# A change to a kernel

A Trainium2 kernel in raw Bass. Each change is traced through the code before it is run; then its result is given, and at the end why.

## The inputs

From the reference program:

~~~python
kernel_name = 'mk_flamingo_gated_d4_seqx_r8_b2ec23'
~~~

The reference program's inputs, by name, type and shape:

~~~text
x: float32 [16, 56, 256]
ctx_512: float32 [16, 1500, 64]
g_xattn: float32 [4]
g_ffn: float32 [4]
L0_xattn_Wq: float32 [256, 256]
L0_xattn_Wkv_expand: float32 [512, 64]
L0_xattn_Wout: float32 [256, 256]
L0_ffn_gate_w: float32 [64, 256]
L0_ffn_e_bias: float32 [64]
L0_ffn_w1: float32 [64, 128, 256]
L0_ffn_w2: float32 [64, 256, 128]
L0_ffn_shared_up_w: float32 [512, 256]
L0_ffn_shared_down_w: float32 [256, 512]
L1_xattn_Wq: float32 [2048, 256]
L1_xattn_w_kc_q: float32 [16, 128, 192]
L1_xattn_w_kc_kv: float32 [16, 128, 64]
L1_xattn_W_qr: float32 [16, 192, 64]
L1_xattn_W_kr: float32 [16, 64, 64]
L1_xattn_Wo: float32 [256, 2048]
L1_ffn_w_gate: float32 [1024, 256]
L1_ffn_w_up: float32 [1024, 256]
L1_ffn_w_down: float32 [256, 1024]
L1_ffn_ln_weight: float32 [1024]
L2_xattn_Wq: float32 [2048, 256]
L2_xattn_w_kc_q: float32 [16, 128, 192]
L2_xattn_w_kc_kv: float32 [16, 128, 64]
L2_xattn_W_qr: float32 [16, 192, 64]
L2_xattn_W_kr: float32 [16, 64, 64]
L2_xattn_Wo: float32 [256, 2048]
L2_ffn_gate_w: float32 [16, 256]
L2_ffn_w_gate: float32 [16, 176, 256]
L2_ffn_w_up: float32 [16, 176, 256]
L2_ffn_w_down: float32 [16, 256, 176]
L3_xattn_Wq: float32 [2048, 256]
L3_xattn_w_kc_q: float32 [16, 128, 192]
L3_xattn_w_kc_kv: float32 [16, 128, 64]
L3_xattn_W_qr: float32 [16, 192, 64]
L3_xattn_W_kr: float32 [16, 64, 64]
L3_xattn_Wo: float32 [256, 2048]
L3_ffn_rms_weight: float32 [256]
L3_ffn_router_w: float32 [256, 8]
L3_ffn_w_gate: float32 [8, 256, 128]
L3_ffn_w_up: float32 [8, 256, 128]
L3_ffn_w_down: float32 [8, 128, 256]
L3_ffn_sw_gate: float32 [256, 128]
L3_ffn_sw_up: float32 [256, 128]
L3_ffn_sw_down: float32 [128, 256]
~~~

## The kernel

This version passes the check below. Parts that the changes do not touch are left out, as marked.

~~~python
from itertools import count
import numpy as np
import concourse.bass as bass
from concourse import mybir
F32, F32R, BF16 = mybir.dt.float32, mybir.dt.float32r, mybir.dt.bfloat16
ALU = mybir.AluOpType
ACT = mybir.ActivationFunctionType
AX = mybir.AxisListType
P = 128
B, S, D = 16, 56, 256
T = B * S
NT = T // P
KD = D // P
HT = T // 2
L, DC = 1500, 64
NL, LP = 12, 125
H = 16
K1 = 128
DQ, DQH = 192, 96
# ... lines 20 to 24 left out
NS0, NG = NB0 - E0, E0 // 8
# ... lines 26 to 33 left out
    def __init__(self, nc, name, events, after=None):
        self.sem = after.sem if after else nc.alloc_semaphore(name)
# ... lines 36 to 38 left out
    def at(self, *event):
        return self.sem, self.value[event]
class Own:
    def __init__(self, nc, name):
        self.sem, self.value = nc.alloc_semaphore(name), 0
# ... lines 44 to 56 left out
    def sem(self, *load):
        return self.sems[self.slot[load]]
    def at(self, *load):
        return self.sems[self.slot[load]], self.value[load]
class Memory:
    def __init__(self, nc):
        self.nc, self.at, self.end, self.n = nc, (nc.sbuf_base + 31) // 32 * 32, nc.sbuf_usable_end, 0
# ... lines 64 to 70 left out
def rope_tables(length, dim):
# ... lines 72 to 74 left out
    return np.repeat(np.sin(angle), 2, axis=-1).astype(f), np.repeat(np.cos(angle), 2, axis=-1).astype(f)
def constants():
# ... lines 77 to 80 left out
    sin, cos = rope_tables(L, DC)
    signed = sin.copy()
    signed[:, :DC // 2] *= -1
    c["cos_k"] = cos.reshape(LP, NL * DC)
    c["sin_k"] = signed.reshape(LP, NL * DC)
    sin, cos = rope_tables(S, DQ)
    halves = [cos[:, :DQH], sin[:, :DQH], cos[:, DQH:], sin[:, DQH:]]
# ... lines 88 to 92 left out
    c["blockdiag"] = bd
    bd = np.zeros((64, NT, P), f)
    for n in range(2 * NT):
        bd[[n, 32 + n], n // 2] = 1
    c["blockdiag2"] = bd
    slot = np.tile((np.arange(CAP0) - CAP0 // 2).astype(f), (P, 1))
    c["slots"] = np.concatenate([slot, slot.T[np.arange(P) % CAP0, 0:1]], 1).astype(f)
    return c
def fold_order(layer, nbuf):
    pairs = H // 2
    steps = [[("fload", layer, p) for p in range(max(nbuf - 1, 1))]]
    for p in range(pairs):
        ahead = [("fload", layer, p + nbuf - 1)] if nbuf > 1 and p + nbuf - 1 < pairs else []
        behind = [("fload", layer, p + 1)] if nbuf == 1 and p + 1 < pairs else []
        steps.append(ahead + [("fu", layer, p)])
        if layer == 2:
            steps.append([("fm", layer, p)] + behind)
        else:
            steps += [[("fm", layer, p)], [("fg", layer, p)], [("fa", layer, p)] + behind]
    return steps
def context_order():
    steps = [[("cload", b) for b in range(4)], [("crot", 0)], [("cadd", 0), ("cload", 4)], [("crot", 1)], [("cadd", 1)]]
    for b in range(B):
        first = [("cstore", b - 1)] if b > 0 else []
        first += [("cload", b + 5)] if b + 5 < B else []
        first += [("crot", b + 2)] if b + 2 < B else []
        last = [("cadd", b + 2)] if b + 2 < B else []
        steps += [first + [("cturn", b, 0)], [], last, [("cturn", b, 1)], []]
    return steps + [[("cstore", B - 1)]]
def expert_order(blocks, side):
    slots = [(n, c) for n in range(blocks) for c in range(2)]
    order, free = [("fetch", n) for n in range(4)] + [("split", 0), ("split", 1), ("route", 0)], FFN_FREE[2 if blocks == NB2 else 3]
    side = list(side)
    for k in range(len(slots) + 4):
        if k < len(slots):
            n, c = slots[k]
            if c == 0 and 4 <= n + 3 < blocks:
                order.append(("fetch", n + 3))
            order.append(("up", n, c))
        if k in (0, 2):
            order.append(("route", 1 + k // 2))
            if k == 2:
                order += [("gload", n) for n in range(free, free + 3)]
        for x in {2: (), 3: (0,), 4: (1, 2)}.get(k, (k - 2,)):
            if 0 <= x < len(slots):
                n, c = slots[x]
                order.append(("gate", n, c))
                order += [("gload", n + 3)] if c == 1 and free <= n < blocks - 3 else []
        if k >= 4:
            order.append(("down", *slots[k - 4]))
            if slots[k - 4] == (blocks - 1, 0):
                order += [t for step in side for t in step]
                side = []
                order.append(("back", 0))
        if k < len(slots):
            n, c = slots[k]
            if side and k >= 2:
                order += side.pop(0)
            if c == 1 and n + 2 < blocks:
                order.append(("split", n + 2))
    return order + [("back", 1)] + ([("make", mt, 0) for mt in range(4, H // 2)] if blocks == NB2 else [])
def folding_ahead():
    pairs, steps = H // 2, []
    more = lambda part, p: [(part, 1, p + FOLD_BUFS[1])] if p + FOLD_BUFS[1] < pairs else []
    for p in range(pairs + 2):
        steps += [[("fu", 1, p)] + more("fload_r", p), [("fm", 1, p)] + more("fload_m", p)] if p < pairs else []
        steps += [[("fg", 1, p - 1)]] if 0 <= p - 1 < pairs else []
        steps += [[("fa", 1, p - 2)] + more("fload_a", p - 2)] if p >= 2 else []
    return steps
def sparse_order(side, last):
    order = [("fetch", n) for n in range(NS0)] + [("logits", 0), ("logits", 1), ("split", 0), ("split", 1)]
    slots, side, last = [(n, c) for n in range(NS0) for c in range(2)], list(side), list(last)
    for k in range(len(slots) + 3):
        if k < len(slots):
# ... lines 167 to 173 stand in the diff
            order.append(("gate", *slots[k - 1]))
        if k >= 3:
# ... lines 176 to 184 stand in the diff
        pick = lambda q: [("pick", q)] + ([("pload", q + 3)] if q + 3 < E0 // 2 else [])
        steps = [([("gsl", 0)] if g == 0 else []) + [("ups", g)], pick(q) if g > 0 else [],
                 [("comb", q - 1)] if g > 0 else [], ([("disp", g + 1, 0)] if more else []) + st(0) + ([("gturn", 0)] if g == 0 else []),
                 [("downs", q), ("downs", q + 1)], ([] if g > 0 else pick(0)) + pick(q + 1) + st(1), [("comb", q)],
                 ([("disp", g + 1, 1)] if more else []) + st(2), [("downs", q + 2), ("downs", q + 3)],
                 pick(q + 2), [("comb", q + 1)] + st(3),
                 [("gsl", g + 1)] if more else [], pick(q + 3), [("comb", q + 2)] + ([("gturn", g + 1)] if more else [])]
        for n, step in enumerate(steps):
            order += step
            if n == 6:
                order += [("wload", e) for e in range(8 * g + 12, min(8 * g + 16, E0))]
            if n == 13:
                order += [("wload", e) for e in range(8 * g + 16, min(8 * g + 20, E0))]
            if (g, n) in ((NG - 2, 0), (NG - 1, 0)):
                order += [(part, 1, g - 4) for part in FOLD_LOADS]
            if side:
                order += side.pop(0)
                if not side:
                    order += [(part, 1, p) for p in range(2) for part in FOLD_LOADS]
            elif g == NG - 1:
                order += last.pop(0)
    assert not side
    order += [("comb", E0 // 2 - 1), ("ot", 0), ("ot", 1)]
    for folds, tasks in TAIL:
        for _ in range(folds):
            order += last.pop(0)
        order += tasks
    assert not last
    return order
def core_order(merged):
    units = [(j, c) for j in range(NT) for c in range(3)]
    makes = [("make", 0, mt, 1) for mt in range(H // 2)] if merged else []
    order = [("queries", 0, n) for n in range(6)]
    order += makes[:2]
    for j in range(NT):
        order.append(("max_tile", 0, j))
        order += makes[{0: 2, 1: 3, 2: 4, 3: 5, 4: 6, 6: 7}[j]:][:1] if makes and j != 5 else []
    order += [("queries", 1, n) for n in range(4)]
    order += [("max_total", 0), ("max_spread", 0)]
    for b in range(B):
        todo = list(units) if b + 1 < B else []
        if b + 2 < B:
            order.append(("load_keys", b + 2))
        if b + 1 < B:
            order.append(("load_keys2", b + 1))
        for phase in range(2):
            for n in range(7):
                if n > 0:
                    order.append(("scores", b, 6 * phase + n - 1))
                if (phase, n) == (0, 3) and b + 1 < B:
                    order += [("queries", b + 1, 4), ("queries", b + 1, 5)]
                for _ in range(1 + (n + phase + 1) % 2 if todo else 0):
                    order.append(("max", b + 1, *todo.pop(0)))
            if phase == 0:
                order.append(("add", b, 3))
            elif b + 1 < B:
                order.append(("max_total", b + 1))
            if phase == 1 and b + 2 < B:
                order += [("queries", b + 2, n) for n in (2, 3)]
            for n in range(6):
                k = 6 * phase + n - 1
                if k >= 0:
                    order.append(("values", b, k))
                elif b > 0:
                    order.append(("values", b - 1, NL - 1))
                if (phase, n) == (0, 1) and b > 0:
                    order.append(("total", b - 1))
                if (phase, n) == (0, 5) and b + 2 < B:
                    order += [("queries", b + 2, n) for n in (0, 1)]
                if (phase, n) == (1, 2):
                    order += [("div", b - 1)] if b > 0 else []
                    order.append(("add", b, 9))
                    order += [("total", b)] if b == B - 1 else []
                if (phase, n) == (1, 3) and b + 1 < B:
# ... lines 259 to 262 left out
    order = [("scores", 0), ("scores", 1), ("soft", 0), ("soft", 1), ("scores", 2), ("sum", 0)]
# ... lines 264 to 271 left out
def bit_order(fold):
    order, fold = [("qin", 0), ("in", 0), ("qin", 1), ("in", 1), ("qin", 2)], list(fold)
    for k in range(NT + 5):
# ... lines 275 to 278 left out
        for _ in range(2):
            if fold:
                order += fold.pop(0)
# ... lines 282 to 307 left out
def upper_uses(order, f):
    out = []
    for t in order:
# ... lines 311 to 314 left out
        elif t[0] == "route" and f == 0 and t[1] == 5:
            out.append(("pos",))
        elif t[0] in ("disp", "gsl", "gturn", "ups", "downs"):
# ... lines 318 to 320 left out
        elif t[0] == "route" and t[1] == (7 if f == 0 else 2):
            out += [("turn_gates", a) for a in range(2)]
        elif t[0] in ("fu", "fm", "fg", "fa", "cturn", "in", "ynorm"):
# ... lines 324 to 336 left out
def build(nc, io, out, steps=8):
# ... lines 338 to 358 left out
    Y = mem.take("Y", [P, NT, D], F32)
# ... lines 360 to 371 left out
    def at(where):
        mem.at = where
# ... lines 374 to 479 left out
    ffn = {f: {} for f in (0, 2, 3)}
    m = ffn[0]
    at(norm_at)
    m["YtL"] = mem.take("YtL", [P, NT, D], F32R)
    at(folded_at)
    m["YtH"] = mem.take("YtH", [P, NT, D], F32R)
# ... lines 486 to 522 left out
    for name, d in (("WS", F32), ("WH", F32R), ("WL", F32R)):
        m[name] = [mem.take(name, [P, 512], d) for _ in range(NS0)]
# ... lines 525 to 530 left out
    m["EW"] = [mem.take("EW", [P, 512], F32) for _ in range(3 * NS0)]
# ... lines 532 to 535 left out
    cos, sin = mem.take("cos_k", [P, NL * DC], F32), mem.take("sin_k", [P, NL * DC], F32)
# ... lines 537 to 549 left out
    m["GT"] = mem.take("slots_turned", [E0, T], BF16)
    SS = nc.dram_tensor("slots_scratch", (E0, T), BF16, kind="Internal").ap()
# ... lines 552 to 557 left out
    for f in (2, 3):
        n_exp, top_n = {2: (E2, TOP2), 3: (E3, TOP3)}[f]
        m = ffn[f]
# ... lines 561 to 581 left out
        m["GT"] = mem.take("GT", [P, T], F32)
# ... lines 583 to 588 left out
    tiles = range(NT)
    rounds = [(r, i) for r in range(8) for i in tiles]
    turns = [(r, i) for r in (0, 1, 2, 4, 5, 6, 8) for i in tiles]
# ... lines 592 to 601 left out
    def flag(name, events, after=None):
# ... lines 603 to 605 left out
    met = count(1)
# ... lines 607 to 641 left out
    out_tiles = [(n, i) for n in range(4) for i in tiles]
# ... lines 643 to 654 left out
    gt_turned, gt_set = flag("gt_turned", gt_halves), flag("gt_set", gt_halves)
# ... lines 656 to 662 left out
    hh_set, hl_set, downed = (flag(n, per_ffn("gate")) for n in ("hh_set", "hl_set", "downed"))
# ... lines 664 to 667 left out
    tokens_high, tokens_low = flag("tokens_high", [(i,) for i in tiles]), flag("tokens_low", [(i,) for i in tiles])
    slot_of_set, w4_set = flag("slot_of_set", once), flag("w_pairs_set", once)
    st_set = flag("st_set", by_part)
    picked_in, xd_set = flag("picked_in", done(FFN[0], "disp")), flag("xd_set", done(FFN[0], "disp"))
# ... lines 672 to 698 left out
    sq_set, ms_set, rms_set, z_set = (flag("", [(i,) for i in tiles], x) for x in (ss_set, c_set, turned_set, xq_set))
# ... lines 700 to 711 left out
    wq_out = one("", 3, after=masks_in)
    eb_in, tri_in, rope_k_in = one("", after=v0_in), one("", after=wq_out), one("", 2, after=fold0_a)
    ss_out = one("", after=tri_in)
# ... lines 715 to 729 left out
    def upper_free(f, use):
        kind, key = use[0], use[1:]
# ... lines 732 to 734 left out
        if kind == "turn_gates" or kind == "back":
            return {"turn_gates": gt_set, "back": x_back}[kind].at(f, *key)
        if kind == "ynorm":
            return yl_set.at({0: 2, 1: 4, 2: 6}[f], *key)
        if kind in ("disp", "gsl", "gturn", "ups", "downs"):
            return {"disp": xd_set, "gsl": gg_set, "gturn": gs_set, "ups": h2_set, "downs": ydl_set}[kind].at(*key)
# ... lines 741 to 743 left out
    for f, order in ((0, FFN[0]), (1, FFN1), (2, FFN[2]), (3, FFN[3])):
# ... lines 745 to 768 left out
    def turned_keys(b, g, odd, row):
        return kt[b % 2][row:row + DC, 6 * g * LP:6 * (g + 1) * LP].rearrange("p (j k l) -> p j k l", k=2, l=LP)[:, :, odd, :]
# ... lines 771 to 778 left out
    def sp_fold_part(e, part, n, p):
        src = lambda name: io[f"a{n}_{name}"][:, 2 * p:2 * p + 2]
# ... lines 781 to 798 left out
    def sp_fold(e, n, p):
        src = lambda name: io[f"a{n}_{name}"][:, 2 * p:2 * p + 2]
# ... lines 801 to 811 left out
        if q >= 0:
            e.wait_ge(*fa_made.at(n, q))
        e.dma_start(buf["wq"][:, :, :], src("Wq")).then_inc(fold_a.sem(n, p), 16)
        e.dma_start(buf["wc"][:, :, :, :], src("WcT")).then_inc(fold_a.sem(n, p), 16)
    def sp_attention(e, n):
        if n == 2:
            sp_keys(e, n, 0)
        if n > 0:
            if n != 2:
                sp_keys2(e, n, 0)
                sp_keys(e, n, 1)
        if n == 2:
            e.dma_start(rope[:, :, :], io["rope_q"]).then_inc(rope_q_in.sem(), 16)
        if n == 2:
            stage_end(e, next(met))
        if n > 0:
            if n == 2:
                sp_keys2(e, n, 0)
            e.dma_start(bd[:, :], io["blockdiag"][0:NT]).then_inc(bd_in.sem(n), 16)
            if n == 2:
                sp_keys(e, n, 1)
            for t in CORES[n]:
                if t[0] == "load_keys":
                    sp_keys(e, n, t[1])
                elif t[0] == "load_keys2":
                    sp_keys2(e, n, t[1])
        stage_end(e, next(met))
        if n == 0:
            e.dma_start(ffn[0]["GW"][:, :, :], io["f0_gate"]).then_inc(gate_in.sem(0), 16)
            for k in range(NS0):
                e.dma_start(ffn[0]["WS"][k][:, :], io["f0_w"][k]).then_inc(ws_in.sem(0, k), 16)
            e.dma_start(ffn[0]["slots"][:, :], io["slots"]).then_inc(slots_in.sem(), 16)
            for k in range(3):
                e.dma_start(WQ[k], rounded[k][:, :]).then_inc(wq_out.sem(), 16)
        if n in (2, 3):
            e.dma_start(ffn[n]["GW"][:, :, :], io[f"f{n}_gate"]).then_inc(gate_in.sem(n), 16)
            if n == 3:
                e.dma_start(ffn[3]["rw"][:, :],
                            io["f3_rms"].rearrange("(a n) -> a n", a=1).broadcast_to([P, D])).then_inc(rms_in_w.sem(), 16)
            for k in range(4):
                e.dma_start(ffn[n]["WS"][k][:, :], io[f"f{n}_w"][k]).then_inc(ws_in.sem(n, k), 16)
        if n == 1:
            for k in range(3):
                e.dma_start(qs[k][:, :], WQ[k]).then_inc(wq_in.sem(k), 16)
        stage_end(e, next(met))
    def gate_rows(f, x):
        if f == 3:
            return (slice(0, P // 2), x), (slice(P // 2, P), x)
        first = x * P // I2
        cut = min((first + 1) * I2 - x * P, P)
        if cut == P:
            return (slice(0, P // 2), first), (slice(P // 2, P), first)
        return (slice(0, cut), first), (slice(cut, P), first + 1)
    def sp_experts(e, f):
        m = ffn[f]
        for kind, *t in FFN[f]:
            if kind == "fetch" and t[0] >= 4:
                n = t[0]
                e.wait_ge(*wh_set.at(f, n - 4))
                e.wait_ge(*wl_set.at(f, n - 4))
                e.dma_start(m["WS"][n % 4][:, :], io[f"f{f}_w"][n]).then_inc(ws_in.sem(f, n), 16)
            elif kind == "gload":
                n, = t
                x = n - FFN_FREE[f]
                if x == 0:
                    e.wait_ge(*gt_set.at(f, 1))
                    e.dma_start(GS[f - 2, 0:(E2 if f == 2 else E3), :], m["GT"][0:(E2 if f == 2 else E3), :]).then_inc(gs_out.sem(f), 16)
                    e.wait_ge(*gs_out.at(f))
                if x >= 3:
                    e.wait_ge(*gated.at(f, n - 3, 1))
                for rows, one_gate in gate_rows(f, x):
                    e.dma_start(m["GB"][x % 3][rows, :],
                                GS[f - 2, one_gate:one_gate + 1, :].broadcast_to([rows.stop - rows.start, T])).then_inc(gb_in.sem(f, n), 16)
# ... lines 885 to 892 stand in the diff
                for odd in range(2):
                    e.dma_start(m["PB"][q % 3][odd * CAP0:(odd + 1) * CAP0, :],
                                SS[2 * q + odd:2 * q + odd + 1, :].broadcast_to([CAP0, T])).then_inc(pb_in.sem(q), 16)
            elif kind == "wload":
                x, = t
                k = x % 4
                if x < 4:
                    e.wait_ge(*wh_set.at(f, k))
                    e.wait_ge(*wl_set.at(f, k))
                elif x < 12:
                    e.wait_ge(*downed.at(f, k, 1))
                else:
# ... lines 905 to 919 stand in the diff
                            io["ctx"][b].rearrange("(p j) d -> p (j d)", j=NL)).then_inc(raw_in.sem(b), 16)
            elif kind == "cstore":
                b = t[0]
                e.wait_ge(*kl_set.at(b, 1))
                e.dma_start(KT[b], kt[b % 2][:, :].bitcast(F32)).then_inc(kt_out.sem(b), 16)
            elif kind == "fload":
                sp_fold(e, *t)
            elif kind in FOLD_LOADS:
                sp_fold_part(e, kind, *t)
        if f in (0, 2):
            e.wait_ge(*(fa_made.at(1, H // 2 - 1) if f == 0 else downed.at(2, NB2 - 1, 1)))
            sp_keys(e, f + 1, 0)
        stage_end(e, next(met))
    def sp_bits(e):
        e.dma_start(lw[:, :], io["f1_ln"].rearrange("(a n) -> a n", a=1).broadcast_to([P, I1])).then_inc(ln_in.sem(), 16)
        begun = False
        for kind, *t in FFN1:
            if kind == "fload":
                sp_fold(e, *t)
            elif not begun:
                begun = True
                for g in range(4):
                    hs = slice(4 * g, 4 * g + 4)
                    e.dma_start(Wq2[g // 2][:, 4 * (g % 2):4 * (g % 2) + 4, :], io["a2_Wq"][:, hs, :]).then_inc(heads_in.sem(g), 16)
                    e.dma_start(Wc2[:, hs, :], io["a2_Wc"][:, hs, :]).then_inc(heads_in.sem(g), 16)
        stage_end(e, next(met))
    def quarter(tile, r):
        return tile[32 * r:32 * r + 16, :, :].rearrange("k (a o) n -> k a o n", o=2)
    def heads_of(name, r):
        return io[name].rearrange("k (a r o) n -> k a r o n", r=4, o=2)[:, :, r]
    def sync_program(e):
        e.dma_start(ident[:, :], io["ident"]).then_inc(ident_in.sem(), 16)
        e.dma_start(X[:, :, :], io["x"].rearrange("b s d -> (b s) d").rearrange("(i p) d -> p i d", p=P)).then_inc(x_in.sem(), 16)
        e.dma_start(gates[:, 0:4], io["g_xattn"].rearrange("(a n) -> a n", a=1).broadcast_to([P, 4])).then_inc(g_in.sem(), 16)
        e.dma_start(gates[:, 4:8], io["g_ffn"].rearrange("(a n) -> a n", a=1).broadcast_to([P, 4])).then_inc(g_in.sem(), 16)
        for tile, name in ((Wq0, "a0_Wq"), (Wk0, "a0_Wk")):
            for r in range(4):
                e.dma_start(quarter(tile, r), heads_of(name, r)).then_inc(fold0_a.sem(), 16)
        e.dma_start(V0[:, :, :], io["ctx"][:, 0:S, :].rearrange("b l d -> l b d")).then_inc(v0_in.sem(), 16)
        e.dma_start(mtf[:, :], io["mask_t"]).then_inc(masks_in.sem(), 16)
        e.wait_ge(*fold0_m.at())
        e.wait_ge(*fold0_a.at())
        for k, name in enumerate(("f1_gate", "f1_up", "f1_down")):
            e.dma_start(raws[k][:, :], io[name]).then_inc(wraw_in.sem(k), 16)
        stage_end(e, next(met))
        for n in range(4):
            sp_attention(e, n)
            if n == 1:
                sp_bits(e)
            else:
                sp_experts(e, n)
        e.dma_start(out.rearrange("b s d -> (b s) d").rearrange("(i p) d -> p i d", p=P), X[:, :, :]).then_inc(x_stored.sem(), 16)
        e.wait_ge(*x_stored.at())
    def pe_turn(e, r, i, bank):
        e.wait_ge(*y_set.at(r, i) if r < 8 else z_set.at(i))
        for kd in range(KD):
            t = e.transpose(psum[:, bank, kd * P:(kd + 1) * P], Y[:, i, kd * P:(kd + 1) * P], ident[:, :])
        t.then_inc(y_turned.sem, 1)
    def pe_fold(e, f, kind, n, p):
        bank = upper(e, f, kind, n, p)
        buf = fold_bufs[n][p % FOLD_BUFS[n]]
        if kind == "fu":
            e.wait_ge(*fold_r.at(n, p))
            wr = buf["wr"]
            for odd in range(2):
                for c in range(2):
                    o = (odd * 2 + c) * DC
                    t = e.matmul(psum[0:DQH, bank, o:o + DC], wr[:, odd, c * DQH:(c + 1) * DQH], wr[:, odd, DQ:DQ + DC],
                                 start=True, stop=True)
            t.then_inc(fu_made.sem, 1)
        elif kind == "fm":
            e.wait_ge(*fold_m.at(n, p))
            for odd in range(2):
                t = e.matmul(psum[odd * DC:(odd + 1) * DC, bank, 0:D], buf["wv"][:, odd, :], buf["wo"][:, odd, :], start=True, stop=True)
# ... lines 994 to 1011 left out
        for kind, n in SETUP:
# ... lines 1013 to 1116 left out
        for kind, p in CORE0:
# ... lines 1118 to 1154 left out
    def pe_core(e, n):
# ... lines 1156 to 1158 left out
        for kind, b, *t in CORES[n]:
# ... lines 1160 to 1187 left out
            elif kind == "scores":
                k = t[0]
                m = g[n, b, k]
                pair, cols = 2 * (m % 2), slice(k * LP, (k + 1) * LP)
# ... lines 1192 to 1197 left out
                for c in range(2):
                    e.matmul(psum[0:LP, pair + c, 0:HT], K1t[b % 3][:, cols], Q1n[b % 3][:, half[c]], start=True, stop=False)
                for c in range(2):
                    i = e.matmul(psum[0:LP, pair + c, 0:HT], K2t[b % 2][:, cols], Q2n[b % 2][:, half[c]], start=False, stop=True)
                i.then_inc(scored.sem, 1)
            elif kind == "values":
# ... lines 1204 to 1207 left out
                for c in range(2):
                    i = e.matmul(psum[c * DC:(c + 1) * DC, 4 + b % 2, 0:HT], V[0:LP, b, k * DC:(k + 1) * DC],
                                 E[g[n, b, k] % NE][0:LP, half[c]], start=k == 0, stop=k == NL - 1)
                i.then_inc(valued.sem, 1)
            elif kind == "total":
# ... lines 1213 to 1223 left out
                for x in terms:
                    for c in range(2):
                        i = e.matmul(psum[c * DC:(c + 1) * DC, bank, 0:HT], ones[0:LP, 0:DC], x[0:LP, half[c]],
# ... lines 1227 to 1251 left out
    def pe_logits(e, f, i):
        m, n_exp = ffn[f], {2: E2, 3: E3}[f]
# ... lines 1254 to 1262 left out
    def pe_up(e, f, n, c):
        m, k = ffn[f], n % 4
# ... lines 1265 to 1273 left out
    def pe_experts(e, f):
        m, blocks, swiglu = ffn[f], FFN_BLOCKS[f], SWIGLU[f]
# ... lines 1276 to 1278 left out
        for kind, *t in FFN[f]:
# ... lines 1280 to 1282 left out
            elif kind == "down":
# ... lines 1284 to 1292 left out
                i.then_inc(downed.sem, 1)
# ... lines 1294 to 1299 left out
            elif kind == "route" and f == 0 and t[0] == 0:
                e.wait_ge(*lt_set.at(1))
                for i in tiles:
                    p = e.transpose(psum[:, 1, i * E0:(i + 1) * E0], m["LT"][:, tok(i)], ident[0:E0, 0:E0])
                p.then_inc(logits_made.sem, 1)
            elif kind == "disp":
                g, kd = t
                bank = upper(e, f, kind, g, kd)
                if (g, kd) == (0, 0):
                    e.wait_ge(*tokens_low.at(NT - 1))
                for i in tiles:
                    if kd == 0 and i % 2 == 0:
                        e.wait_ge(*st_set.at(g, i // 2))
                    for k, y in enumerate((m["YtH"], m["YtL"])):
# ... lines 1314 to 1316 left out
            elif kind == "gsl":
# ... lines 1318 to 1321 left out
                product(e, psum[0:16, bank, :], [(m["W4"][:, i, 4 * g:4 * g + 4, :].rearrange("p q k -> p (q k)"), m["ST"][g % 2][:, i, :])
                                                 for i in tiles]).then_inc(gate_summed.sem, 1)
# ... lines 1324 to 1359 left out
            elif kind == "route" and f == 0 and t[0] == 5:
                bank = upper(e, f, "pos")
                e.wait_ge(*mask_set.at())
                for i in tiles:
# ... lines 1364 to 1366 left out
            elif kind == "route" and t[0] == (7 if f == 0 else 2):
# ... lines 1368 to 1374 left out
            elif kind == "cturn":
# ... lines 1376 to 1378 left out
                for j in range(3):
                    p = e.transpose(psum[:, bank, j * LP:(j + 1) * LP], V[0:LP, b, (6 * g + 2 * j) * DC:(6 * g + 2 * j + 2) * DC],
                                    ident[0:LP, 0:LP])
# ... lines 1382 to 1390 left out
    def pe_back(e, f, c):
        for g, group in enumerate(BACK[c]):
            bank = upper(e, f, "back", c, g)
            e.wait_ge(*ot_set.at(f, c))
            for k, i in enumerate(group):
                for m in range(KD):
                    t = e.transpose(psum[:, bank, k * D + m * P:k * D + (m + 1) * P], ffn[f]["OT"][:, m, tok(i)], ident[:, :])
# ... lines 1398 to 1406 left out
    def pe_bits(e):
        for kind, *t in FFN1:
            if kind == "in":
# ... lines 1410 to 1412 left out
                for kd in range(KD):
                    p = e.transpose(psum[:, bank, kd * P:(kd + 1) * P], Y[:, i, kd * P:(kd + 1) * P], ident[:, :])
# ... lines 1415 to 1446 left out
        met = count(1)
# ... lines 1448 to 1500 left out
        for kind, n in SETUP:
# ... lines 1502 to 1549 left out
        for kind, p in CORE0:
# ... lines 1551 to 1570 left out
    def act_core(e, n):
# ... lines 1572 to 1574 left out
        for kind, b, *t in CORES[n]:
# ... lines 1576 to 1590 left out
            elif kind == "scores":
# ... lines 1592 to 1600 left out
                e.activation(E[m % NE][0:LP, :].rearrange("p (c q) -> p c q", c=2), psum[0:LP, pair:pair + 2, 0:HT],
# ... lines 1602 to 1614 left out
    def low_part(e, n, i):
        e.wait_ge(*ch_set.at(n, i))
        e.tensor_tensor(CL[i % 3][:, :, :], QR[:, :, tok(i)], CH[i % 3][:, :, :].bitcast(F32),
                        ALU.subtract).then_inc(low_flag(n, i).sem, 1)
# ... lines 1619 to 1645 left out
    def act_norm(e, r, i):
        e.wait_ge(*rstd_set.at(r, i))
        e.activation(Y[:, i, :], X[:, i, :], ACT.Identity, scale=rstd[:, i:i + 1], bias=shift[:, i:i + 1]).then_inc(y_set.sem, 1)
    def act_project_turn(e, n, i):
        act_turn(e, TURNED_NORM[n], i, 4 + i % 4)
        if n == 0:
            e.activation(ffn[0]["YtH"][:, i, :], Y[:, i, :], ACT.Copy).then_inc(tokens_high.sem, 1)
    def act_square(e, i):
        m = ffn[3]
# ... lines 1655 to 1657 left out
        e.activation(m["sq"][:, :], Y[:, i, :], ACT.Square, accum_out=m["ss"][:, i:i + 1]).then_inc(sq_set.sem, 1)
    def act_split(e, f, n):
        m = ffn[f]
        e.wait_ge(*ws_in.at(f, n))
        if n >= 4:
            e.wait_ge(*downed.at(f, n - 4, 1))
        e.activation(m["WH"][n % 4][:, :], m["WS"][n % 4][:, :], ACT.Copy).then_inc(wh_set.sem, 1)
    def act_up(e, f, n, c):
# ... lines 1666 to 1669 left out
        e.activation(ffn[f]["R"][x % 4][:, :], psum[:, upper_bank[f, ("up", n, c, 0)], 0:HT],
                     ACT.Silu if SWIGLU[f] else ACT.Relu).then_inc(r_set.sem, 1)
    def act_experts(e, f):
        m, free, swiglu = ffn[f], FFN_FREE[f], SWIGLU[f]
        for kind, *t in FFN[f]:
# ... lines 1675 to 1680 left out
            elif kind == "gate":
# ... lines 1682 to 1689 left out
                if x >= 4:
                    e.wait_ge(*downed.at(f, (x - 4) // 2, c))
                e.activation(m["HH"][x % 4][:, :], m["HF"][x % 4][:, :], ACT.Copy).then_inc(hh_set.sem, 1)
            elif kind == "route" and t[0] == 0:
# ... lines 1694 to 1704 left out
            elif kind == "disp":
# ... lines 1706 to 1730 left out
            elif kind == "cturn":
# ... lines 1732 to 1735 left out
                for odd in range(2):
                    i = e.activation(turned_keys(b, g, odd, 0), psum[odd * DC:(odd + 1) * DC, upper_bank[f, (kind, b, g)], 0:3 * LP]
                                     .rearrange("p (j l) -> p j l", l=LP), ACT.Copy)
# ... lines 1739 to 1741 left out
            elif kind == "ot" or (kind == "back" and f != 0):
                c, = t
                e.wait_ge(*(combined.at(E0 // 2 - 1, c) if f == 0 else downed.at(f, FFN_BLOCKS[f] - 1, c)))
# ... lines 1745 to 1765 left out
    def act_bits(e):
        for kind, *t in FFN1:
# ... lines 1768 to 1792 left out
            elif kind == "apply":
                i, = t
                e.wait_ge(*rstd_set.at(4, i))
                e.activation(Y[:, i, :], X[:, i, :], ACT.Identity, scale=rstd[:, i:i + 1], bias=shift[:, i:i + 1]).then_inc(y_set.sem, 1)
# ... lines 1797 to 1801 left out
        met = count(1)
# ... lines 1803 to 1822 left out
                act_experts(e, n)
            stage_end(e, next(met))
    def pool_rstd(e, r, i):
        e.wait_ge(*var_set.at(r, i))
        e.tensor_tensor(rstd[:, i:i + 1], rstd[:, i:i + 1], exponent[:, 0:1], ALU.pow).then_inc(rstd_set.sem, 1)
    def pool_scales(e, r, i):
        e.wait_ge(*var_set.at(r, i))
        e.tensor_tensor(rstd[:, i:i + 1], rstd[:, i:i + 1], exponent[:, 0:1], ALU.pow).then_inc(*pool_own.up())
        e.wait_ge(*pool_own.now())
        e.tensor_tensor(shift[:, i:i + 1], shift[:, i:i + 1], rstd[:, i:i + 1], ALU.mult).then_inc(rstd_set.sem, 1)
    def pool_core(e, n):
        g = {k: i for i, k in enumerate(per_core("scores"))}
        sums, lows = [], False
        e.memset(Q2n[0][0:DC, :].bitcast(F32), 0.0)
        for k in K2t:
            e.memset(k[0:DC, :].bitcast(F32), 0.0).then_inc(*pool_own.up())
        e.wait_ge(*pool_own.now())
        for k in K2t:
            e.memset(k[0:NT, :].bitcast(F32), 1.0).then_inc(*pool_own.up())
        e.wait_ge(*pool_own.now())
        e.nop().then_inc(rows_ready.sem, 1)
        for kind, b, *t in CORES[n]:
            if kind == "queries" and t[0] >= 4:
                odd = t[0] - 4
                if odd == 0:
                    e.wait_ge(*q1_set.at(n, b, 3))
                    if b >= 2:
                        e.wait_ge(*scored.at(n, b - 2, NL - 1))
                    if sums:
                        e.wait_ge(*sum_set.at(*sums[-1]))
                else:
                    e.wait_ge(*pool_own.now())
                raw, high, low = query_parts(Q1n[b % 3], Q2n[b % 2], b, odd, odd, DC)
                e.tensor_tensor(low, raw, high.bitcast(F32), ALU.subtract).then_inc(*(pool_own.up() if odd == 0 else (q2_set.sem, 1)))
                lows = (n, b, 5)
            elif kind == "scores" and by_pool(b, t[0]):
                k = t[0]
                if lows:
                    e.wait_ge(*q2_set.at(*lows))
                    lows = False
                a, x = SA[b % 2], E[g[n, b, k] % NE]
                if k == 1:
                    a, x = E[g[n, b, 0] % NE], E[g[n, b, 1] % NE]
                    if b >= 2:
                        e.wait_ge(*small_made.at(n, "total", b - 2))
                else:
                    e.wait_ge(*sum_set.at(n, b, ADDED[ADDED.index(k) - 1]))
                if k in PAIRED:
                    x = SB[list(PAIRED).index(k)]
                    e.wait_ge(*pair_set.at(n, b, k))
                else:
                    e.wait_ge(*exp_set.at(n, b, k))
                e.tensor_tensor(SA[b % 2][0:LP, :], a[0:LP, :], x[0:LP, :], ALU.add).then_inc(sum_set.sem, 1)
                sums.append((n, b, k))
    def pool_core0(e):
        for kind, p in CORE0:
            if kind == "sum":
                for odd in range(2):
                    e.wait_ge(*rden0_set.at(p, odd))
                    e.tensor_tensor(scores_of(p, odd), scores_of(p, odd), rden0[p % 3][:, odd, :].unsqueeze(2).broadcast_to([QT, 8, S]),
                                    ALU.mult).then_inc(norm0_set.sem, 1)
    def pool_project(e, n):
        if n == 0:
            low_part(e, n, 0)
        if low_by_pool(n, 1):
            low_part(e, n, 1)
        for i in tiles:
            if i + 2 < NT and low_by_pool(n, i + 2):
                low_part(e, n, i + 2)
            pool_scales(e, 1 + 2 * n, i)
            if n != 1 and i - SPLIT_AT[n] in (0, 1):
                pool_split(e, n, i - SPLIT_AT[n])
            if n == 3 and i >= 2:
# ... lines 1896 to 1904 stand in the diff
        e.tensor_tensor(rr3, rr3, exponent[:, 0:1], ALU.pow).then_inc(rms_set.sem, 1)
    def pool_split(e, f, n):
        m = ffn[f]
        e.wait_ge(*wh_set.at(f, n))
        e.tensor_tensor(m["WL"][n % 4][:, :], m["WS"][n % 4][:, :], m["WH"][n % 4][:, :].bitcast(F32),
# ... lines 1910 to 1915 stand in the diff
                    pool_split(e, f, t[0])
            elif kind == "gate":
                n, c = t
                u = (2 * n + c) % 4
                e.wait_ge(*hh_set.at(f, n, c))
                e.tensor_tensor(m["HL"][u][:, :], m["HF"][u][:, :], m["HH"][u][:, :].bitcast(F32), ALU.subtract).then_inc(hl_set.sem, 1)
            elif kind == "pick":
                q, = t
                e.wait_ge(*pb_in.at(q))
                if q == 0:
                    e.wait_ge(*slots_in.at())
                if q == 2:
                    e.wait_ge(*w4_set.at())
                if q >= 3:
                    e.wait_ge(*combined.at(q - 3, 1))
                e.tensor_scalar(m["S"][q % 3][:, :], m["PB"][q % 3][:, :], m["slots"][:, CAP0:CAP0 + 1], None,
                                ALU.is_equal).then_inc(s_set.sem, 1)
            elif kind == "crot":
                b, = t
                x, d = V[:, b, :].rearrange("p (j d) -> p j d", d=DC), DC // 2
                sin3 = sin[0:LP, :].rearrange("p (j d) -> p j d", d=DC)
                if b == 0:
                    e.wait_ge(*rope_k_in.at())
                e.wait_ge(*raw_in.at(b))
                if b > 0:
                    e.wait_ge(*v_set.at(b - 1))
                e.tensor_tensor(rot[0:LP, :, 0:d], x[0:LP, :, d:DC], sin3[:, :, 0:d], ALU.mult)
                e.tensor_tensor(rot[0:LP, :, d:DC], x[0:LP, :, 0:d], sin3[:, :, d:DC], ALU.mult).then_inc(rot_set.sem, 1)
            elif kind == "back" and f != 3:
                for group in BACK[t[0]]:
                    for i in group:
                        pool_scales(e, {0: 2, 2: 6}[f], i)
    def pool_bits(e):
        for kind, *t in FFN1:
            if kind == "square":
                i, = t
                if i == 0:
                    e.wait_ge(*ln_in.at())
                e.wait_ge(*ss_set.at(i))
                e.tensor_tensor(Hb[:, i, :], Hb[:, i, :], lw[:, :], ALU.mult).then_inc(hw_set.sem, 1)
            elif kind == "rms":
                i, = t
                e.wait_ge(*rms_in.at(i))
                e.tensor_tensor(rr[:, i:i + 1], rr[:, i:i + 1], exponent[:, 0:1], ALU.pow).then_inc(rms_out.sem, 1)
            elif kind == "down":
                pool_scales(e, 4, t[0])
    def gpsimd_program(e):
        met = count(1)
        e.wait_ge(*constant.at())
        for i in tiles:
            pool_rstd(e, 0, i)
        stage_end(e, next(met))
        for n in range(4):
            if n == 2:
                for u in range(2 * H):
                    e.wait_ge(*terms_set.at(u))
                    if u >= 4:
                        e.wait_ge(*uq_made.at((u - 4) // 2))
                    tm, tu = terms[u % 2], turned[u % 4]
                    e.tensor_tensor(tu[:, 0, :], tm[:, 0, :], tm[:, 1, :], ALU.subtract)
                    e.tensor_tensor(tu[:, 1, :], tm[:, 2, :], tm[:, 3, :], ALU.add).then_inc(turned_set.sem, 1)
            if n == 2:
                stage_end(e, next(met))
            if n == 0:
                pool_core0(e)
            else:
                pool_core(e, n)
                low_part(e, n, 0)
            stage_end(e, next(met))
            pool_project(e, n)
            stage_end(e, next(met))
            if n == 1:
                pool_bits(e)
            else:
# ... lines 1990 to 1999 left out
    def dve_apply(e, r, i):
        e.wait_ge(*rstd_set.at(r, i))
        e.tensor_scalar(Y[:, i, :], X[:, i, :], mv[:, i, 0:1], rstd[:, i:i + 1], ALU.subtract, ALU.mult).then_inc(y_set.sem, 1)
    def dve_turn(e, r, i, bank):
        e.wait_ge(*yh_set.at(r, i))
        e.tensor_tensor(YL[:, :, tok(i)], psum[:, bank, 0:KD * P].rearrange("p (k n) -> p k n", k=KD),
                        YH[:, :, tok(i)].bitcast(F32), ALU.subtract).then_inc(yl_set.sem, 1)
    def dve_fold_m(e, n, p, bank):
        e.wait_ge(*mh_set.at(n, p))
        e.tensor_tensor(ML[:, p, :], psum[:, bank, 0:D], MH[:, p, :].bitcast(F32), ALU.subtract).then_inc(ml_set.sem, 1)
    def dve_fold_a(e, n, p, bank, scale):
        e.wait_ge(*ah_set.at(n, p))
        e.scalar_tensor_tensor(AL[:, :, tok(p)], psum[:, bank, 0:KD * P].rearrange("p (k n) -> p k n", k=KD), scale,
                               AH[:, :, tok(p)].bitcast(F32), ALU.mult, ALU.subtract).then_inc(al_set.sem, 1)
    def dve_setup(e):
# ... lines 2015 to 2020 left out
        for i in tiles:
# ... lines 2022 to 2024 left out
        for kind, n in SETUP:
# ... lines 2026 to 2035 left out
    def dve_rope_queries(e):
        def head_weights(h):
            bh, bl = (x[h % 4][:, :, :].rearrange("p k q -> p (k q)") for x in (BH, BL))
            e.wait_ge(*bh_set.at(h))
            e.tensor_tensor(bl, psum[:, 0, 0:KD * DQ], bh.bitcast(F32), ALU.subtract).then_inc(bl_set.sem, 1)
# ... lines 2041 to 2075 left out
        for kind, p in CORE0:
# ... lines 2077 to 2097 left out
    def dve_core(e, n):
# ... lines 2099 to 2102 left out
        for kind, b, *t in CORES[n]:
# ... lines 2104 to 2130 left out
            elif kind == "add":
# ... lines 2132 to 2135 left out
                e0, e1 = (E[g[n, b, x] % NE][0:LP, :] for x in PAIRED[k])
                e.tensor_tensor(SB[list(PAIRED).index(k)][0:LP, :], e0, e1, ALU.add).then_inc(pair_set.sem, 1)
# ... lines 2138 to 2148 left out
    def dve_ternary(e, step):
# ... lines 2150 to 2159 left out
        e.scalar_tensor_tensor(q, raw, sw[:, step:step + 1], q, ALU.is_gt, ALU.subtract).then_inc(*dve_own.up())
    def dve_router(e, f):
        m = ffn[f]
# ... lines 2163 to 2165 left out
        e.tensor_tensor(m["GL"][:, :, :], m["GW"][:, :, :], m["GH"][:, :, :].bitcast(F32), ALU.subtract).then_inc(gate_w_set.sem, 1)
    def dve_project(e, n):
# ... lines 2168 to 2170 left out
        for i in range(NT + behind + 1 if behind else NT):
# ... lines 2172 to 2187 left out
            if n in (2, 3) and i == NT + 1:
                e.memset(ffn[n]["probs"][:, :, :], BIG).then_inc(*dve_own.up())
# ... lines 2190 to 2193 left out
    def dve_largest(e, i):
        e.wait_ge(*y_set.at(3, i))
        e.tensor_reduce(am[:, i:i + 1], Y[:, i, :], AX.X, ALU.max, apply_absolute_value=True).then_inc(*dve_own.up())
    def dve_rms(e, k):
        m = ffn[3]
# ... lines 2199 to 2205 left out
        if 0 <= i < NT:
            e.wait_ge(*rms_set.at(i))
            e.scalar_tensor_tensor(Y[:, i, :], Y[:, i, :], m["rr"][:, i:i + 1], m["rw"][:, :], ALU.mult, ALU.mult).then_inc(z_set.sem, 1)
# ... lines 2209 to 2211 left out
    def choose(e, values, n, tiles_of):
        v8, left, mask = tiles_of
        for i in tiles:
# ... lines 2215 to 2217 left out
        for i in tiles:
# ... lines 2219 to 2226 left out
    def dve_gates(e, f):
        m = ffn[f]
        n = {2: E2, 3: E3}[f]
        for a, w in enumerate((512, T - 512)):
            cols, bank = slice(a * 512, a * 512 + w), upper_bank[f, ("turn_gates", a)]
            e.wait_ge(*gt_turned.at(f, a))
            e.tensor_copy(m["GT"][0:n, cols], psum[0:n, bank, 0:w]).then_inc(gt_set.sem, 1)
    def dve_route0(e, step):
        m = ffn[0]
# ... lines 2236 to 2246 left out
        elif step == 1:
            e.wait_ge(*dve_own.now())
            for i in tiles:
# ... lines 2250 to 2257 left out
        elif step == 3:
# ... lines 2259 to 2261 left out
            e.tensor_scalar(m["low"][:, :, :], gm[:, :, :], 1.0, 1e30, ALU.subtract, ALU.mult).then_inc(*dve_own.up())
# ... lines 2263 to 2277 left out
        elif step == 7:
            for a, wide in enumerate((512, T - 512)):
                e.wait_ge(*gt_turned.at(0, a))
                e.tensor_copy(m["GT"][:, a * 512:a * 512 + wide], psum[0:E0, upper_bank[0, ("turn_gates", a)], 0:wide]).then_inc(gt_set.sem, 1)
        else:
# ... lines 2283 to 2297 left out
            e.tensor_tensor(m["W4"][:, :, :, 2:4], by_pair, m["W4"][:, :, :, 0:2].bitcast(F32), ALU.subtract).then_inc(w4_set.sem, 1)
    def dve_route(e, f, step):
        m = ffn[f]
        n, pr, ex = (E2 if f == 2 else E3), m["probs"], m["lexp"]
        if step == 0:
# ... lines 2303 to 2306 left out
            e.tensor_tensor(ex[:, :, :], lg, spread(m["lmax"], n), ALU.subtract).then_inc(logits_dve.sem, 1)
# ... lines 2308 to 2330 left out
    def dve_up(e, f, n, c):
        m, x = ffn[f], 2 * n + c
# ... lines 2333 to 2338 left out
    def dve_experts(e, f):
        m, free, swiglu = ffn[f], FFN_FREE[f], SWIGLU[f]
        for kind, *t in FFN[f]:
# ... lines 2342 to 2351 left out
            elif kind == "st":
# ... lines 2353 to 2376 left out
            elif kind == "downs":
# ... lines 2378 to 2380 left out
                e.scalar_tensor_tensor(m["YDL"][q % 3][:, :], psum[:, upper_bank[f, (kind, q)], 0:D], m["gs"][q // 4 % 2][:, q % 4:q % 4 + 1],
                                       m["YDH"][q % 3][:, :].bitcast(F32), ALU.mult, ALU.subtract).then_inc(ydl_set.sem, 1)
            elif kind == "route":
# ... lines 2384 to 2387 left out
            elif kind == "crot":
                b, = t
                if b == 0:
                    e.wait_ge(*rope_k_in.at())
                e.wait_ge(*rot_set.at(b))
                e.tensor_tensor(V[0:LP, b, :], V[0:LP, b, :], cos[0:LP, :], ALU.mult).then_inc(cos_set.sem, 1)
            elif kind == "cadd":
                b, = t
                x = V[0:LP, b, :].rearrange("p (j d) -> p j d", d=DC)
                e.wait_ge(*cos_set.at(b))
                e.tensor_tensor(x, x, rot[0:LP, :, :], ALU.add).then_inc(v_set.sem, 1)
            elif kind == "cturn":
                b, g = t
                e.wait_ge(*kh_set.at(b, g))
                for odd in range(2):
                    i = e.tensor_tensor(turned_keys(b, g, odd, DC), psum[odd * DC:(odd + 1) * DC, upper_bank[f, (kind, b, g)], 0:3 * LP]
                                        .rearrange("p (j l) -> p j l", l=LP), turned_keys(b, g, odd, 0).bitcast(F32), ALU.subtract)
# ... lines 2405 to 2434 left out
    def dve_bits(e):
# ... lines 2436 to 2444 left out
        for kind, *t in FFN1:
            if kind == "qin":
                i, = t
                quantise(e, Y[:, i, :], sx[:, i:i + 1], xq_set)
# ... lines 2449 to 2486 left out
        met = count(1)
# ... lines 2488 to 2558 left out
def program(nc, arrays, steps=8):
    io = {k: nc.dram_tensor("in_" + k, v.shape, F32, kind="ExternalInput").ap() for k, v in arrays.items()}
    out = nc.dram_tensor("out", (B, S, D), F32, kind="ExternalOutput").ap()
    build(nc, io, out, steps)
# ... lines 2563 to 2570 left out
~~~

## The check

Each version is built for the chip and then run in the instruction-level simulator with its race detector on. The run must end, and the outputs must be finite and agree with the reference within bounds. A version can fail by a data race, a semaphore race, a deadlock, NaN or inf, wrong values, a read of memory that it has not written, or a refusal by the build. The simulator fills memory that was never written with NaN and refuses most reads of bytes that still belong to an earlier tile.

## Change 1, to the kernel above

~~~diff
--- before.py
+++ after.py
@@ -167,7 +167,7 @@
             n, c = slots[k]
             order.append(("up", n, c))
             if k == 0:
-                order += [("route", r) for r in range(5)] + [("wload", e) for e in range(4)]
+                order += [("route", r) for r in range(5)] + side.pop(0) + [("wload", e) for e in range(4)]
             if c == 1 and n + 2 < NS0:
                 order.append(("split", n + 2))
         if 0 <= k - 1 < len(slots):
@@ -176,9 +176,9 @@
             order.append(("down", *slots[k - 3]))
         if k == len(slots):
             order.append(("route", 5))
-    order += [("wload", e) for e in range(4, 12)] + side.pop(0)
-    order += [("route", 6)] + [("st", 0, a) for a in range(4)] + [("route", 7), ("disp", 0, 0), ("route", 8), ("disp", 0, 1)]
-    order += [("st", 1, a) for a in range(4)] + [("pload", q) for q in range(3)]
+    order += [("wload", e) for e in range(4, 8)]
+    order += [("route", 6)] + [("st", 0, a) for a in range(4)] + [("route", 7), ("disp", 0, 0), ("swrite",), ("tables",), ("route", 8), ("disp", 0, 1)]
+    order += [("st", 1, a) for a in range(4)] + [("pload", q) for q in range(3)] + [("wload", e) for e in range(8, 12)]
     for g in range(NG):
         q, more = 4 * g, g + 1 < NG
         st = lambda a: [("st", g + 2, a)] if g + 2 < NG else []
@@ -885,8 +885,6 @@
             elif kind == "pload":
                 q, = t
                 if q == 0:
-                    e.wait_ge(*gt_set.at(0, 1))
-                    e.dma_start(SS[:, :], m["GT"][:, :]).then_inc(ss_out.sem(), 16)
                     e.wait_ge(*ss_out.at())
                 if q >= 3:
                     e.wait_ge(*s_set.at(q - 3))
@@ -905,15 +903,18 @@
                     e.wait_ge(*sunk.at((x - 12) // 2))
                 e.dma_start(m["EW"][x % 12][:, :], io["f0_w"][NS0 + x]).then_inc(ew_in.sem(x), 16)
             elif kind == "route" and f == 0 and t[0] == 0:
+                e.wait_ge(*wq_out.at())
                 e.dma_start(m["eb"][:, :], io["f0_bias"].rearrange("(a n) -> a n", a=1).broadcast_to([P, E0])).then_inc(eb_in.sem(), 16)
                 e.dma_start(m["tri"][:, :], io["before"]).then_inc(tri_in.sem(), 16)
+            elif kind == "swrite":
+                e.wait_ge(*gt_set.at(0, 1))
+                e.dma_start(SS[:, :], m["GT"][:, :]).then_inc(ss_out.sem(), 16)
+            elif kind == "tables":
+                e.wait_ge(*downed.at(f, NS0 - 1, 1))
+                e.dma_start(cos[0:LP, :], io["cos_k"]).then_inc(rope_k_in.sem(), 16)
+                e.dma_start(sin[0:LP, :], io["sin_k"]).then_inc(rope_k_in.sem(), 16)
             elif kind == "cload":
                 b = t[0]
-                if b == 0:
-                    e.wait_ge(*wq_out.at())
-                    e.wait_ge(*downed.at(f, NS0 - 1, 1))
-                    e.dma_start(cos[0:LP, :], io["cos_k"]).then_inc(rope_k_in.sem(), 16)
-                    e.dma_start(sin[0:LP, :], io["sin_k"]).then_inc(rope_k_in.sem(), 16)
                 if b >= 4:
                     e.wait_ge(*v_set.at(b - 4))
                 e.dma_start(V[0:LP, b, :],
@@ -1896,9 +1897,6 @@
                 pool_rms(e, i - 2)
         for i in (NT - 2, NT - 1) if n == 3 else ():
             pool_rms(e, i)
-        for i in tiles if n == 0 else ():
-            e.wait_ge(*tokens_high.at(i))
-            e.tensor_tensor(ffn[0]["YtL"][:, i, :], Y[:, i, :], ffn[0]["YtH"][:, i, :].bitcast(F32), ALU.subtract).then_inc(tokens_low.sem, 1)
     def pool_rms(e, i):
         rr3 = ffn[3]["rr"][:, i:i + 1]
         e.wait_ge(*ms_set.at(i))
@@ -1910,6 +1908,9 @@
                         ALU.subtract).then_inc(wl_set.sem, 1)
     def pool_experts(e, f):
         m = ffn[f]
+        for i in tiles if f == 0 else ():
+            e.wait_ge(*tokens_high.at(i))
+            e.tensor_tensor(m["YtL"][:, i, :], Y[:, i, :], m["YtH"][:, i, :].bitcast(F32), ALU.subtract).then_inc(tokens_low.sem, 1)
         for kind, *t in FFN[f]:
             if kind == "split":
                 if t[0] >= 2:
~~~

### Trace

1. The hunks in order.
- `sparse_order`, `k == 0`: `side.pop(0)` (the first side step) goes between routes 0–4 and `("wload", 0..3)`.
- `sparse_order`, after the slots: wloads 4–7 stay, the pop goes away, `("swrite",)` and `("tables",)` come after `("disp", 0, 0)`, and wloads 8–11 come after ploads 0–2.
- `pload`: loses the `gt_set` wait and the `SS` store, keeps the `ss_out` wait.
- `route 0` on SP: gains the `wq_out` wait.
- New kinds: `swrite` (GT to SS, `ss_out`) and `tables` (cos and sin, `rope_k_in`).
- `cload 0`: loses the `wq_out` wait, the `downed` wait and both table loads.
- Pool: the seven `YtL` subtractions move from the end of `pool_project` to the start of `pool_experts`, f = 0.

2. The side list. `context_order` begins with `[("cload", b) for b in range(4)]`. The call to `sparse_order` is not printed; with context steps first in `side`, the pop yields these four. It happens once, at k = 0, where it formerly happened once after the loop. The remaining steps are consumed from the same point in the group loop, so `assert not side` and the position of the fold loads after exhaustion are unchanged.

3. SP order after the edit, with its waits:
- route 0: `wq_out`, then eb and tri.
- cload 0–3: no wait.
- wload 0–3: `wh_set` and `wl_set` of k.
- wload 4–7: `downed(0..3, 1)`.
- swrite: `gt_set(0, 1)`.
- tables: `downed(3, 1)`.
- pload 0: `ss_out`, then ploads 1–2.
- wload 8–11: `downed(0..3, 1)`, already passed.

4. Do the early V loads overwrite live bytes? cload 0–3 write `V[0:LP, b, :]`, b = 0..3. The removed waits were `wq_out` and `downed(f, NS0 - 1, 1)`. The first survives: `e.wait_ge(*wq_out.at())` now stands at route 0, earlier on the same sequencer. So the store from `rounded` has finished reading before a V load is issued. The second now guards only cos and sin. Whether V[0..3] shares bytes with a buffer of the static blocks depends on the left-out `take` lines; nothing printed shows an overlap.

What is printed bears on it: `EW` is 12 tiles of 2 KiB, and WS, WH and WL are 4 tiles of 2 KiB each. The waits fit EW[0..3] with `wh_set`/`wl_set` and EW[4..11] with `downed`, so the EW slots appear to be reused static weights. V must stay live beside EW through the groups where `crot`, `cadd` and `cturn` run. V therefore is unlikely to lie on those weight slots. This remains the least visible access.

5. Later V loads: cload 4 and up wait `v_set.at(b - 4)`. `cadd 0` depends on `cos_set(0)`, which follows `rope_k_in`, which follows `tables` and thus `downed(3, 1)`. The rest of V is guarded as before.

6. Do the tables arrive before use, and over dead bytes? Pool at `crot 0` and DVE at `crot 0` both wait `rope_k_in.at()`. The event still has two loads, 32 counts. `rope_k_in` follows `fold0_a` on one semaphore; SP waited `fold0_a.at()` in `sync_program` long before, so its full count had landed. The `downed(3, 1)` wait is repeated directly before the two loads. Is there a `crot` ahead of `tables` in the list? `crot 0` is the next side step, popped first in g = 0, after `tables`. Nothing waits ahead of its producer.

7. Shared semaphore `wq_out` → `tri_in` → `ss_out`. By the `after=` arguments the values are 48, 64, 80. Completion of DMAs is not FIFO per issuing engine, as the Trainium skill page "DMA: Bandwidth & Descriptors" states, so a wait for 48 with tri in flight could be met by mixed increments. The new order waits 48 before tri is issued, so only the three stores can meet it. For 80, swrite is issued after `gt_set(0, 1)`. The routing lines that consume tri are not printed, but swrite's guard is the same wait as before the move; tri still precedes it by the whole route chain. The wait for 80 is the total of all five DMAs, so no partial mix can meet it.

8. SS store and its readers. `swrite` reads GT after both copies of route 7: DVE increments `gt_set` for a = 0 and a = 1, and the wait is on a = 1, whose producer follows a = 0 on one engine. The skill calls the VectorE queue strict FIFO, and the value counts both completions. pload 0 then waits `ss_out` before any `PB` broadcast from `SS`; ploads 1 and 2 stand behind it on the same sequencer.

Does PB lose a guard with the removed cload waits? No: wload 7 and `tables` both wait `downed(3, 1)` ahead of it.

9. Can SP deadlock? swrite waits on route 7, produced by PE and DVE. Route 7 precedes swrite in the order, and the static chain uses WS loads issued in `sp_attention`. EW 8–11 now stand behind `ss_out`. Does an earlier step need them? Groups take eight experts (`NG = E0 // 8`), so group 0 uses EW 0–7, loaded before swrite. Group 1 uses 8–15; wload 8–11 are issued before group 0 begins in SP's order, and wload 12 waits `sunk(0)` as before. The ploads q ≥ 3 wait `s_set(q - 3)`, and Pool's pick 0 needs only `pb_in(0)` and slots. No cycle appears.

10. Pool `YtL`. Previously the seven subtractions ended before `stage_end`; now they open `pool_experts`. Operands are the same: Y, YtH viewed as F32, output F32R, all SBUF, legal for GpSimd. Each waits `tokens_high.at(i)`, raised by ACT in `act_project_turn`, before its own stage end; all seven are already met at entry. The only printed reader is PE at `disp (0, 0)`: `e.wait_ge(*tokens_low.at(NT - 1))`, the 7th increment. The subtractions wait only on `tokens_high`, so no wait of theirs can close a cycle.

11. Is Y rewritten while Pool reads it, now that no barrier intervenes? Apart from the subtractions themselves, whose `YtL` lies on Y at `norm_at`, the next writes to Y are the norms of r = 2, gated by `rstd_set`, which Pool raises in `pool_scales` at `back`, after these subtractions and after groups that need `tokens_low`. For YtL itself, `norm_at` is its tenant address in `ffn[0]`; the write happens later than before, so the other engines' project-stage uses of those bytes have finished at the barrier. Fold work for layer 1 comes in the groups and tail, after the first disp has waited for tokens_low. The neighbours on Pool, `split` and `gate`, start a little later, with their flags still in order.

12. New kinds on other engines. The printed loops unpack `kind, *t`, so `("swrite",)` gives an empty list and falls through the printed `elif` branches. The first branches of some loops and of `upper_uses` are not printed.

13. Weighing. The dropped waits all reappear ahead of the accesses they served: `wq_out` at route 0, `downed(3, 1)` before the tables, `gt_set` before the store; `ss_out` still stands before the broadcasts. The riskiest new access is the early V[0..3] load, whose visible guard is `e.wait_ge(*wq_out.at())`; should V share bytes with a static-block buffer, a data race would be the first failure. No printed line shows such sharing. The forecast is a pass.

Verdict before the run: it passes the check (chance of passing: 74 in 100).

### Result

The version passed the check. It also gave the right result on a Trainium2 chip.

## Why change 1 passed

A near version failed with a semaphore race:

~~~text
SemaphoreRace: SP (I-443) waits for semaphore $225 dma_mask_t0 >= 64, which can be met by SP (I-435) (incremented it to 32), SP (I-436) (incremented it to 48), SP (I-437) (incremented it to 64) and also by SP (I-436) (incremented it to 48), SP (I-437) (incremented it to 64), SP (I-441) (incremented it to 80): on hardware the wait may pass after either.
~~~

From that version to this one:

~~~diff
--- before.py
+++ after.py
@@ -904,4 +904,5 @@
                 e.dma_start(m["EW"][x % 12][:, :], io["f0_w"][NS0 + x]).then_inc(ew_in.sem(x), 16)
             elif kind == "route" and f == 0 and t[0] == 0:
+                e.wait_ge(*wq_out.at())
                 e.dma_start(m["eb"][:, :], io["f0_bias"].rearrange("(a n) -> a n", a=1).broadcast_to([P, E0])).then_inc(eb_in.sem(), 16)
                 e.dma_start(m["tri"][:, :], io["before"]).then_inc(tri_in.sem(), 16)
@@ -915,6 +916,4 @@
             elif kind == "cload":
                 b = t[0]
-                if b == 0:
-                    e.wait_ge(*wq_out.at())
                 if b >= 4:
                     e.wait_ge(*v_set.at(b - 4))
~~~

The near version broke on the semaphore that `wq_out = one("", 3, after=masks_in)` puts on the mask load's count, and that `tri_in` and `ss_out` continue. The mask load takes it to 16, the three stores to `WQ` to 32, 48 and 64, the `tri` load to 80, the `SS` store to 96.

`e.wait_ge(*wq_out.at())` asks for 64. At route 0 it stands before the `tri` load is issued, so only the three stores can meet it.

The near version left this wait at `cload` 0. Hunk 1 moved that step to just after routes 0–4, so `tri` was already in flight. The message shows it: I-435, I-436 and I-437 can meet 64, and so can I-436, I-437 and I-441. I-441, which takes the count to 80, is the `tri` load, the only printed DMA counted on this semaphore between the stores and the wait. The wait could then pass with one store unfinished.

In the kernel before change 1 the wait also stood after `tri`. There SP had first waited `downed(3, 1)` at `wload` 7 and 11, behind route 5; that PE or DVE had consumed `tri` by then is likely, its lines being left out.

The rule is the message's. The DMA page of the Trainium skill agrees: completion is not FIFO per issuing engine.

The trace in hindsight. Step 7 decided it: the wait precedes the issue of `tri`.

Step 7 is false in "the values are 48, 64, 80": the mask load counts first, so they are 64, 80 and 96, and the message's >= 64 and 80 confirm the first two. The same slip makes "The wait for 80 is the total of all five DMAs" false: the `ss_out` wait is for 96, the total of six. Its "waits 48" is likewise 64. The ordering argument is unaffected.

Step 4 rested on left-out `take` lines for V's address, and step 12 on unprinted branches; the passing run closes both for the checker, and the chip gave the right result.

To carry over. When a step with a wait is moved earlier on a queue whose DMAs share one semaphore, check that no later DMA counted on that semaphore is issued before the wait unless its completion is already ordered ahead of it or its increment is ordered after those that the wait counts.
